# Three-layer graph propagation of user and item embeddings with sigmoid ratings

A Trainium2 kernel in raw Bass, and a series of changes to it. Each change is traced through the code, then its result is given.

The kernel sorts the graph's edges into chunks of 512, propagates the embeddings through three layers, and rates 1024 users against 12500 items. In each layer, 79 bodies of eight chunks build one-hot selections on the vector engine, form messages on the tensor and scalar engines, and scatter them from the GpSimd queue into rows of `posts` in DRAM. A second loop of 79 trips loads `posts` back through the two `got` buffers; the tensor engine sums eight units per buffer in PSUM, and the vector engine adds the sums into `new`. Counting semaphores order the engines, and several of them start at a positive count so that the first trips find their buffers free. The last phase multiplies the user and item embeddings in split form and applies a sigmoid with a per-user bias.

## The inputs

The reference program's inputs, by name, type and shape:

~~~text
r_users: int32 [1024]
L0_rec_emb_user: float32 [6250, 64]
L0_rec_emb_item: float32 [12500, 64]
L0_rec_bias_user: float32 [6250, 1]
L0_rec_bias_item: float32 [12500, 1]
L0_rec_mm_emb_user: float32 [6250, 16]
L0_rec_mm_emb_item: float32 [12500, 16]
L0_rec_graph_vals: float32 [250000]
L0_rec_graph_rows: int32 [250000]
L0_rec_graph_cols: int32 [250000]
~~~

## The kernel

This version passes the check below. Parts that the changes do not touch are left out, as marked.

~~~python
import itertools
from contextlib import ExitStack
import concourse.bass as bass
from concourse import mybir
FP32 = mybir.dt.float32
BF16 = mybir.dt.bfloat16
I32 = mybir.dt.int32
ALU = mybir.AluOpType
ACT = mybir.ActivationFunctionType
AX = mybir.AxisListType
P = 128
USERS, ITEMS, F, MINI = 6250, 12500, 64, 16
NODES = USERS + ITEMS
NNZ = 250000
BATCH = 1024
LAYERS = 3
TILES = -(-NODES // P)
LOG_N = 18
WIDE = (1 << LOG_N) // P
LOG_WIDE = LOG_N - 7
T = 1960
LAST_E = NNZ - (P - 1) * T
FILL_ROW = 255 * P
SENTINEL = -float(1 << 100)
SUPERS = -(-TILES // 2)
BLOCK = 4
CHUNK = P * BLOCK
RUNS = TILES + 2
PAD = BLOCK - 1
PER_SUPER = PAD * (RUNS - 1) + CHUNK - 1
REAL = -(-(NNZ + SUPERS * PER_SUPER) // CHUNK)
DUMMIES = REAL * CHUNK - NNZ
EXTRA = DUMMIES - SUPERS * PER_SUPER
NEVER = 1.0e6
HALF = 64
ROWS_M = 3 * HALF
MWIDE = 16 * ROWS_M
CHUNKS_M = 4 * ROWS_M
SKIP = CHUNKS_M - REAL
CH0 = SKIP // 8 * 8
CHUNKS = CHUNKS_M - CH0
BODIES = CHUNKS // 8
P0 = CH0 // 4
B_FIRST = (2 * HALF * 1024 - DUMMIES) // WIDE
B_EDGE = 2 * HALF * 1024 - DUMMIES - B_FIRST * WIDE
B_LEN = (HALF - B_FIRST) * WIDE
assert CH0 % 4 == 0 and BODIES * 8 == CHUNKS and 0 < B_EDGE < WIDE
PIECE_P = [(P0, HALF, HALF + P0), (HALF, 2 * HALF, 0), (2 * HALF, ROWS_M, 2 * HALF)]
UB = 64
MOST_BLOCKS = (NNZ + SUPERS * (PAD * TILES + PAD)) // BLOCK
UNITS = -(-(MOST_BLOCKS + TILES * (UB - 1)) // UB)
IU = 8
ITERS = -(-UNITS // IU)
ITERS += ITERS % 2
UNITS = ITERS * IU
UCOLS = -(-UNITS // P)
POSTS = UNITS * UB
ROW = BLOCK * F + BLOCK
HROW = ROW // 2
assert POSTS % P == 0 and (POSTS // P) % 4 == 0
HG = 14
HIST = T // HG
assert HIST * HG == T and HIST % 2 == 0
VALUES = TILES + 1
PASSES = [(k, [j for j in range(k - 1, -1, -1) if j >= 9] if k > LOG_WIDE else [],
           [j for j in range(k - 1, -1, -1) if j < 9 or k <= LOG_WIDE]) for k in range(1, LOG_N + 1)]
WITHIN = {7: 0, 8: 1, 2: 2, 3: 3, 4: 4, 5: 5, 6: 6, 0: 7, 1: 8, 9: 9, 10: 10}
UTILES = -(-USERS // P)
U_LANES = USERS - (UTILES - 1) * P
I_FIRST = UTILES * P - USERS
I_TILES = (NODES // P) - UTILES
I_LAST = NODES - (NODES // P) * P
PIECES = [(UTILES, UTILES + 12), (UTILES + 12, TILES), (0, UTILES)]
TOT_DONE = len(PIECES)
SPLIT = 21
SPLITS = TILES // SPLIT
assert SPLITS * SPLIT == TILES
PARTS = 3
XT = PARTS * F
NB = 500
MT = BATCH // P
def build(nc, users, emb_u, emb_i, bias_u, bias_i, mm_u, mm_i, vals, rows, cols, out):
    lanes_d = nc.dram_tensor("lanes_d", [1, CHUNKS_M * CHUNK], BF16)
    dummies_d = nc.dram_tensor("dummies_d", [1, B_LEN], I32)
    delta_d = nc.dram_tensor("delta_d", [1, SUPERS * RUNS], FP32)
    posts = nc.dram_tensor("posts", [POSTS + CHUNKS * P, ROW], FP32)
    bias_parts = nc.dram_tensor("bias_parts", [3, ITEMS], BF16)
    unit_map = nc.dram_tensor("unit_map", [P, UCOLS], I32)
    user_rows = nc.dram_tensor("user_rows", [P * UTILES, F], FP32)
    out_v = out.rearrange("(p m) n -> p m n", m=MT)
    posts_flat = posts.rearrange("r w -> (r w)")
    with ExitStack() as ctx:
        def sb(name, shape, dt):
            return ctx.enter_context(nc.sbuf_tensor(name, shape, dt))
        def sem(name):
            return ctx.enter_context(nc.semaphore(name))
# ... lines 97 to 123 left out
        def table(a, n, rows_=SUPERS):
            return total[0:rows_, a:a + n]
        W = RUNS + 1
# ... lines 127 to 146 left out
        hot = [ring[:, 2816 + s * CHUNK:2816 + (s + 1) * CHUNK].bitcast(BF16).rearrange("p (k e) -> p k e", k=2) for s in range(4)]
        msg = ring[:, 4864:4864 + 8 * ROW].rearrange("p (s w) -> p s w", w=ROW)
        vring = ring[:, 6944:6976].rearrange("p (h e) -> p h e", h=2)
        dring = ring[:, 6976:6984].bitcast(I32).rearrange("p (h e) -> p h e", h=2)
        drows = ring[:, 6984:6984 + 4 * RUNS].rearrange("p (s r) -> p s r", r=RUNS)
        picked = ring[:, 9040:9040 + 4 * RUNS].rearrange("p (s r) -> p s r", r=RUNS)
        found = ring[:, 7740:7748].rearrange("p (h e) -> p h e", h=2)
        rring = ring[:, 7756:7764].rearrange("p (h e) -> p h e", h=2)
        run_m = ring[:, 7764:7764 + CHUNKS]
        order_m = ring[:, 8400:8400 + CHUNKS]
        order_i = ring[:, 9040:9040 + CHUNKS].bitcast(I32)
        super_r = ring[0:1, 9680:9680 + CHUNKS].bitcast(I32)
        rest = [ring[:, s * SPLIT * F:(s + 1) * SPLIT * F].rearrange("p (t f) -> p t f", f=F) for s in range(2)]
        got = [ring[:, s * IU * HROW:(s + 1) * IU * HROW].rearrange("p (u w) -> p u w", w=HROW) for s in range(2)]
# ... lines 161 to 186 left out
        ones_f = sb("ones_f", [P, P], FP32)
        zeros = sb("zeros", [P, RUNS], FP32)
        wide_lane = sb("wide_lane", [P, P, 8], BF16)
        turn_i = sb("turn_i", [P, 8], I32)
        gray_i = sb("gray_i", [P, 1], I32)
        turn = sb("turn", [P, 8], FP32)
        back = sb("back", [P, 2], FP32)
        rank_i = sb("rank_i", [P, 2], I32)
        rank_f = sb("rank_f", [P, 2], FP32)
        edges = sb("edges", [P, 4], FP32)
        unit_no = sb("unit_no", [P, UCOLS], I32)
        unit_tile = sb("unit_tile", [P, UCOLS], FP32)
        unit_word = sb("unit_word", [P, UCOLS], I32)
        who = sb("who", [P, MT], I32)
        who_f = sb("who_f", [P, 4, MT], FP32)
        who_i = sb("who_i", [P, 4, MT], I32)
# ... lines 203 to 206 left out
        psum = ctx.enter_context(nc.psum_tensor("psum", [P, 8, 512], FP32))
# ... lines 208 to 251 left out
        s_xr = sem("s_xr")
        s_x2 = sem("s_x2")
        s_x3 = sem("s_x3")
        s_taken = sem("s_taken")
        s_clean = sem("s_clean")
        s_idx = [sem(f"s_idx{h}") for h in range(2)]
        s_drow = [sem(f"s_drow{c}") for c in range(4)]
        s_rring = sem("s_rring")
        s_placing = sem("s_placing")
        s_orders = sem("s_orders")
        s_lane = sem("s_lane")
        s_pace = sem("s_pace")
        s_sppace = sem("s_sppace")
        s_drused = sem("s_drused")
        s_ringed = sem("s_ringed")
# ... lines 267 to 304 left out
        def piece_of(n):
            return max(k + 1 for k, (a, b) in enumerate(PIECES) for _, t, m in batches[n] if t < b and a < t + m)
        def width(n):
            return sum(k for _, _, k in batches[n]) * P
        def pair(of, bit, way):
            at = WITHIN[bit] if way == 1 or bit < LOG_WIDE else bit - LOG_WIDE
            v = of[:, 0:WIDE].rearrange("p (a w c) -> p a w c", w=2, c=1 << at)
            return [v[:, :, 0, :]], [v[:, :, 1, :]]
        def merged(of, bit, way):
            if way == 2 and bit == 10:
                cuts = ((0, WIDE, WIDE // 2), (WIDE, MWIDE, HALF))
            elif way == 2:
                cuts = ((0, MWIDE, 512 if bit == 9 else 1 << (bit - LOG_WIDE)),)
            else:
                cuts = ((0, MWIDE, 1 << WITHIN[bit]),)
            views = [of[:, a:b].rearrange("p (a w c) -> p a w c", w=2, c=c) for a, b, c in cuts]
            return [v[:, :, 0, :] for v in views], [v[:, :, 1, :] for v in views]
        def group(of, g):
            if g == 2:
                return [of[:, WIDE:MWIDE].rearrange("p (k o s) -> p o k s", o=2, s=HALF)]
            return [of[:, 0:WIDE].rearrange("p (o k s) -> p o k s", o=2, s=P)[:, :, :, g * HALF:(g + 1) * HALF]]
        def by_row(of, p):
            if p == 2 * HALF:
                return of[:, WIDE:MWIDE].rearrange("p (k o s) -> p s o k", o=2, s=HALF)
            s, n = (HALF + P0, HALF - P0) if p == P0 else (0, HALF)
            return of[:, 0:WIDE].rearrange("p (o k s) -> p s o k", o=2, s=P)[:, s:s + n, :, :]
        MSTEPS_HIGH = [16, 15, 14, 13, 12, 11, 10, 9]
        MSTEPS_LOW = [8, 7, 6, 5, 4, 3, 2, 1, 0]
        TURNS = 2 * (LOG_N - LOG_WIDE)
        SORT_STEPS = sum(len(a) + len(b) for _, a, b in PASSES)
        KEY_SORTED = SORT_STEPS + 4 * TURNS
        KEY_M1 = KEY_SORTED + 6
        KEY_HIGH = KEY_M1 + 2 + len(MSTEPS_HIGH)
        KEY_M2 = KEY_HIGH + 6
        KEY_LOW = KEY_M2 + len(MSTEPS_LOW)
        KEY_M3 = KEY_LOW + 6
        LOAD_HIGH = SORT_STEPS + 2 + len(MSTEPS_HIGH)
        LOAD_LOW = LOAD_HIGH + len(MSTEPS_LOW)
# ... lines 343 to 348 left out
        AT_SORTED = (SORT_STEPS + TURNS) % 2
        AT_M1 = 1 - AT_SORTED
        AT_HIGH = (AT_M1 + 1 + len(MSTEPS_HIGH)) % 2
        AT_M2 = 1 - AT_HIGH
        AT_LOW = (AT_M2 + len(MSTEPS_LOW)) % 2
        AT_M3 = 1 - AT_LOW
        AHEADS = SORT_STEPS + 1 + len(MSTEPS_HIGH) + len(MSTEPS_LOW)
        block = ctx.enter_context(nc.Block())
        @block.sync
        def _(sp):
# ... lines 359 to 374 left out
            for a, b in ((0, per // 4), (per // 4, per // 2), (per // 2, 3 * per // 4), (3 * per // 4, per)):
                sp.dma_start(posts_v[:, a:b, :], blank.rearrange("p (o w) -> p o w", o=1).broadcast_to([P, b - a, 4 * ROW])).then_inc(s_zeroed, 16)
            sp.wait_ge(s_uword, 1)
            sp.dma_start(unit_map[:, :], unit_word[:, :]).then_inc(s_umap, 16)
            sp.wait_ge(s_umap, 16)
            sp.dma_start(unit_off[0:1, :], unit_map.rearrange("(o p) j -> o (p j)", o=1)).then_inc(s_uoff, 16)
            sp.wait_ge(s_delta, 1)
            sp.dma_start(delta_d.rearrange("o (c r) -> (o c) r", r=RUNS), delta).then_inc(s_deltad, 16)
            sp.wait_ge(s_dkeys, 2)
            sp.dma_start(dummies_d[0:1, 0:B_EDGE], edge_f.bitcast(I32)).then_inc(s_dkout, 16)
# ... lines 385 to 402 left out
            for layer in range(LAYERS):
                done = layer * CHUNKS
                sp.wait_ge(s_x3, (layer + 1) * SPLITS)
                with sp.Fori(0, BODIES) as i:
                    for h in range(2):
                        sp.wait_ge(s_hots, i * 8 + (done + h * 4 + 4))
                        sp.sem_inc(s_sppace, 1)
                        sp.dma_start(idx[h], lanes_d[0:1, bass.ds(i * (8 * CHUNK) + (CH0 + h * 4) * CHUNK, 4 * CHUNK)].broadcast_to([P, 4 * CHUNK])).then_inc(s_idx[h], 16)
                        if layer == 0:
                            _, at = nc.values_load_multi_w_load_instructions(
                                super_r[0:1, bass.ds(i * 8 + h * 4, 4)], engines=(mybir.EngineType.SP,), min_val=0,
                                max_val=(SUPERS - 1) * RUNS, skip_runtime_bounds_check_because="the chip clamps each above")
                            for c in range(4):
                                sp.wait_ge(s_drused, i * 8 + (h * 4 + c + 1))
                                sp.sem_inc(s_sppace, 1)
                                sp.dma_start(drows[:, c, :], delta_d[0:1, bass.ds(at[c], RUNS)].broadcast_to([P, RUNS])).then_inc(s_drow[c], 16)
                for h in range(2):
                    sp.wait_ge(s_scat[h], 64 * BODIES * (layer + 1))
                with sp.Fori(0, ITERS // 2) as i:
                    for s in range(2):
                        sp.wait_ge(s_p3, i * 4 + (layer * 2 * ITERS + 2 * s + 2))
                        sp.sem_inc(s_sppace, 1)
                        sp.wait_ge(s_spread, i * 2 + (layer * ITERS + s + 1))
                        sp.sem_inc(s_sppace, 1)
                        sp.dma_start(got[s], posts_flat[bass.ds(i * (2 * IU * UB * ROW) + s * IU * UB * ROW, IU * UB * ROW)].rearrange(
                            "(u p w) -> p u w", u=IU, w=HROW)).then_inc(s_got[s], 16)
            sp.wait_ge(s_tot, TOT_DONE)
            sp.dma_start(user_rows.rearrange("(p t) f -> p (t f)", p=P), total[:, 0:UTILES * F]).then_inc(s_urows, 16)
            sp.wait_ge(s_biasd, 48)
            sp.dma_start(items_3b[F:F + 3, :], bias_parts[:, :]).then_inc(s_biast, 16)
            with sp.Fori(0, ITEMS // NB) as j:
                for m in range(MT):
                    sp.wait_ge(s_sig, j * MT + (MT + m + 1))
                    sp.dma_start(out_v[:, m, bass.ds(j * NB, NB)], rated[:, m, :]).then_inc(s_out[m], 16)
            for m in range(MT):
                sp.wait_ge(s_out[m], 16 * (ITEMS // NB))
        @block.scalar
        def _(act):
# ... lines 441 to 446 left out
            def ahead():
                if steps:
                    act.wait_ge(s_load, steps)
                else:
                    act.wait_ge(s_vals, 32)
                    act.wait_ge(s_blank, 4)
                if turns:
                    act.wait_ge(s_lturn, 4 * turns)
                nc.scalar.activation(loads[1 - at][:, 0:WIDE], loads[at][:, 0:WIDE], ACT.Copy).then_inc(s_ahead, 1)
            def bring():
                act.wait_ge(s_load, steps)
                for b in range(4):
                    act.wait_ge(s_turned, 8 * turns + 4 + b + 1)
                    nc.scalar.activation(loads[1 - at][:, b * 512:(b + 1) * 512], psum[:, 4 + b, :],
                                         ACT.Copy).then_inc(s_lturn, 1)
# ... lines 462 to 474 left out
            for b in range(4):
                act.wait_ge(s_turned, TN_M1 + 6 + b + 1)
                nc.scalar.activation(loads[AT_M1][:, b * 512:(b + 1) * 512], psum[:, 6 + b % 2, :], ACT.Copy).then_inc(s_lturn, 1)
            def ahead_m(n, at):
                act.wait_ge(s_load, n)
                nc.scalar.activation(loads[1 - at], loads[at], ACT.Copy).then_inc(s_ahead, 1)
# ... lines 481 to 486 left out
            for b in range(6):
                act.wait_ge(s_turned, TN_M2 + 6 + b + 1)
                nc.scalar.activation(loads[AT_M2][:, b * 512:(b + 1) * 512], psum[:, 6 + b % 2, :], ACT.Copy).then_inc(s_lturn, 1)
            act.wait_ge(s_lturn, LT_M2)
            for n in range(len(MSTEPS_LOW)):
                ahead_m(LOAD_HIGH + n, (AT_M2 + n) % 2)
            act.wait_ge(s_load, LOAD_LOW)
            for b in range(6):
                act.wait_ge(s_turned, TN_M3 + 6 + b + 1)
                nc.scalar.activation(loads[AT_M3][:, b * 512:(b + 1) * 512], psum[:, 6 + b % 2, :], ACT.Copy).then_inc(s_lturn, 1)
            act.wait_ge(s_decoded, 1)
            act.wait_ge(s_x0, 1)
            act.wait_ge(s_zeroed, 64)
            def cast_one(layer, q):
                a, b = q * SPLIT, (q + 1) * SPLIT
                nc.scalar.activation(xparts[:, a:b, 0, :], new3[:, a:b, :], ACT.Copy).then_inc(s_x1, 1)
            def cast_two(layer, q):
                a, b = q * SPLIT, (q + 1) * SPLIT
                act.wait_ge(s_xr, layer * SPLITS + q + 1)
                nc.scalar.activation(xparts[:, a:b, 1, :], rest[q % 2], ACT.Copy).then_inc(s_x2, 1)
            for layer in range(LAYERS):
                done = layer * CHUNKS
                if layer:
                    act.wait_ge(s_add, layer * UNITS + 2 * IU)
                cast_one(layer, 0)
                for q in range(SPLITS):
# ... lines 513 to 515 left out
                with act.Fori(0, BODIES) as i:
                    for n in range(8):
                        h, c = n // 4, n % 4
                        if c == 0:
                            act.wait_ge(s_ringed, i * 2 + (layer * BODIES * 2 + h + 1))
                        act.wait_ge(s_sent, i * 8 + (done + n + 5))
                        for b in range(BLOCK):
# ... lines 523 to 538 left out
            def stage(n):
                act.wait_ge(s_tot, TOT_DONE - len(PIECES) + piece_of(n))
                if n >= 2:
                    act.wait_ge(s_it, n - 1)
                for q, t, k in batches[n]:
                    last = nc.scalar.activation(
                        istage[:, n % 2, q:q + k, :, :],
                        total[:, t * F:(t + k) * F].rearrange("p (t o f) -> p t o f", t=k, o=1).broadcast_to([P, k, 2, F]),
                        ACT.Copy, scale=1.0 / (LAYERS + 1))
                last.then_inc(s_stage, 1)
            def second(n):
                act.wait_ge(s_rest1, n + 1)
                w = width(n)
                if n >= 2:
                    act.wait_ge(s_placed, n - 1)
                nc.scalar.activation(part2[:, n % 2, 0:w], rest1[:, n % 2, 0:w], ACT.Copy).then_inc(s_part2, 1)
# ... lines 555 to 570 left out
            act.sem_inc(s_sig, MT)
            def rate(j, first):
                for m in range(MT):
                    act.wait_ge(s_rate, j * MT + (m + 1))
                    if not first:
                        act.wait_ge(s_out[m], j * 16)
                    nc.scalar.activation(rated[:, m, :], psum[:, m, 0:NB], ACT.Sigmoid,
                                         bias=who_bias[:, m:m + 1]).then_inc(s_sig, 1)
# ... lines 579 to 582 left out
        def _(pool):
            pool.iota(iota_i[:, :], pattern=[[1, RUNS]], base=0, channel_multiplier=0).then_inc(s_const, 1)
            pool.iota(lane_i[:, :], pattern=[[1, 1]], base=0, channel_multiplier=1).then_inc(s_const, 1)
            pool.iota(unit_no[:, :], pattern=[[1, UCOLS]], base=0, channel_multiplier=UCOLS).then_inc(s_const, 1)
            pool.iota(nom_i[:, 0:RUNS], pattern=[[PAD, RUNS]], base=0, channel_multiplier=PER_SUPER).then_inc(s_const, 1)
            pool.iota(nom_i[:, RUNS:RUNS + 1], pattern=[[1, 1]], base=PER_SUPER, channel_multiplier=PER_SUPER).then_inc(s_const, 1)
            pool.iota(each_i, pattern=[[1, PER_SUPER]], base=0, channel_multiplier=PER_SUPER).then_inc(s_const, 1)
            pool.iota(run_i.rearrange("p (r e) -> p r e", e=PAD), pattern=[[1, RUNS - 1], [0, PAD]], base=256,
# ... lines 591 to 593 left out
            pool.wait_ge(s_bkeys, 1)
            pool.iota(order_i, pattern=[[P, CHUNKS]], base=(CH0 - SKIP) * P, channel_multiplier=0).then_inc(s_orders, 1)
            pool.wait_ge(s_zeroed, 64)
            for layer in range(LAYERS):
# ... lines 598 to 601 left out
                with pool.Fori(0, BODIES) as i:
                    for n in range(8):
# ... lines 604 to 606 left out
                        pool.indirect_dma_start(
                            out=posts[:, :], out_offset=bass.IndirectOffsetOnAxis(ap=dring[:, h, c:c + 1], axis=0),
                            in_=msg[:, n, :], in_offset=None).then_inc(s_scat[h], 16)
                with pool.Fori(0, ITERS // 2) as i:
                    for s in range(2):
# ... lines 612 to 623 left out
            for m in range(MT):
                pool.indirect_dma_start(
                    out=who_bias[:, m:m + 1], out_offset=None, in_=bias_u[:, :],
                    in_offset=bass.IndirectOffsetOnAxis(ap=who_i[:, 0, m:m + 1], axis=0)).then_inc(s_whobias, 16)
            pool.wait_ge(s_urows, 16)
            for m in range(MT):
                pool.indirect_dma_start(
                    out=who_emb[:, m, :], out_offset=None, in_=user_rows[:, :],
                    in_offset=bass.IndirectOffsetOnAxis(ap=who_i[:, 3, m:m + 1], axis=0)).then_inc(s_uemb, 16)
        @block.vector
        def _(dve):
            chain = [0]
            def link(ins):
                chain[0] += 1
                ins.then_inc(s_dve, 1)
                dve.wait_ge(s_dve, chain[0])
# ... lines 640 to 657 left out
            link(nc.vector.tensor_scalar(rank_i[:, 1:2], lane_i[:, :], 3, 5, ALU.bitwise_and, ALU.logical_shift_left))
            nc.vector.tensor_scalar(ident[:, :], iota_l[:, :], lane_f[:, 0:1], None, ALU.is_equal)
            nc.vector.tensor_scalar(earlier[:, :], iota_l[:, 0:SUPERS], lane_f[:, 0:1], None, ALU.is_gt).then_inc(s_ready, 1)
            nc.vector.tensor_copy(wide_lane[:, :, :], iota_l[:, :].rearrange("p (l o) -> p l o", o=1).broadcast_to([P, P, 8]))
            nc.vector.tensor_scalar(lane_f[:, 1:2], lane_f[:, 0:1], float(P), None, ALU.add)
            nc.vector.tensor_scalar(late[:, :], lane_f[:, 0:1], float(SUPERS - 1), NEVER, ALU.is_equal, ALU.mult)
            nc.vector.tensor_scalar(edges[:, 0:1], lane_f[:, 0:1], 256.0, 256.0 + RUNS - 1, ALU.mult, ALU.add)
            nc.vector.tensor_copy(rank_f[:, :], rank_i[:, :])
            link(nc.vector.tensor_tensor(gray_i[:, :], gray_i[:, :], lane_i[:, :], ALU.bitwise_xor))
            for b in range(6):
                nc.vector.tensor_scalar(turn_i[:, b:b + 1], gray_i[:, :], b, 1, ALU.logical_shift_right, ALU.bitwise_and)
            nc.vector.tensor_scalar(turn_i[:, 6:7], lane_i[:, :], 6, 1, ALU.logical_shift_right, ALU.bitwise_and)
            link(nc.vector.tensor_scalar(turn_i[:, 7:8], lane_i[:, :], 1, None, ALU.bitwise_and))
            nc.vector.tensor_tensor(rank_f[:, 0:1], rank_f[:, 0:1], rank_f[:, 1:2], ALU.add)
            link(nc.vector.tensor_scalar(turn[:, :], turn_i[:, :], -2.0, 1.0, ALU.mult, ALU.add))
            nc.vector.tensor_scalar(back[:, 0:1], turn[:, 7:8], -1.0, None, ALU.mult)
# ... lines 674 to 679 left out
            link(nc.vector.tensor_copy(col_b, bits_b))
            def hot_group(i, s, first):
                if not first:
                    dve.wait_ge(s_hotused, i * 2 + (s - 1))
                of = [b[:, bass.ds(i * (2 * HG) + s * HG, HG)].rearrange("p (o c) -> p o c", o=1) for b in (col_b, row_b)]
                split = SUPERS * HG
                nc.vector.tensor_tensor(hots[s][:, 0:split].rearrange("p (v c) -> p v c", c=HG), of[0].broadcast_to([P, SUPERS, HG]),
                                        value_no[:, 0:SUPERS, :], ALU.is_equal)
                nc.vector.tensor_tensor(hots[s][:, split:split + VALUES * HG].rearrange("p (v c) -> p v c", c=HG), of[1].broadcast_to([P, VALUES, HG]),
                                        value_no[:, :, :], ALU.is_equal).then_inc(s_hot, 1)
# ... lines 690 to 710 left out
            small = mini.rearrange("p t (f o) -> p (t f) o", o=1)
            nc.vector.tensor_tensor(new4, new4, small.broadcast_to([P, TILES * MINI, F // MINI]), ALU.add).then_inc(s_x0, 1)
            dve.wait_ge(s_hotused, HIST)
            link(nc.vector.memset(incl, 0.0))
# ... lines 715 to 745 left out
            dve.wait_ge(s_perrow, 1)
            link(nc.vector.tensor_scalar(units_i, per_tile, float(UB - 1), None, ALU.add))
            link(nc.vector.tensor_scalar(units_i, units_i, UB.bit_length() - 1, None, ALU.logical_shift_right))
            link(nc.vector.tensor_copy(units, units_i))
            link(nc.vector.tensor_tensor_scan(upto, units, zeros[:, 0:TILES], 0.0, ALU.add, ALU.add))
            link(nc.vector.tensor_tensor(base, upto, units, ALU.subtract))
            nc.vector.memset(delta, float(POSTS + (SKIP - CH0) * P))
            link(nc.vector.scalar_tensor_tensor(blocks[:, 0:TILES], base[0:SUPERS, :], float(UB), ahead_p, ALU.mult, ALU.add))
            link(nc.vector.scalar_tensor_tensor(delta[:, 1:TILES + 1], start[:, 1:TILES + 1], -1.0 / BLOCK, blocks[:, 0:TILES], ALU.mult, ALU.add))
            dve.sem_inc(s_delta, 1)
            n_b = unit_no[:, :].rearrange("p (j o) -> p j o", o=1).broadcast_to([P, UCOLS, TILES])
            u_b = upto.rearrange("p (o t) -> p o t", o=1).broadcast_to([P, UCOLS, TILES])
            link(nc.vector.tensor_tensor(below, u_b, n_b, ALU.is_le))
            link(nc.vector.tensor_reduce(unit_tile[:, :], below, AX.X, ALU.add))
            nc.vector.tensor_scalar(unit_word[:, :], unit_tile[:, :], float(TILES - 1), float(F),
                                    ALU.min, ALU.mult).then_inc(s_uword, 1)
            dve.wait_ge(s_who, 16)
            link(nc.vector.tensor_copy(who_f[:, 0, :], who[:, :]))
# ... lines 764 to 768 left out
            nc.vector.scalar_tensor_tensor(who_i[:, 3, :], who_i[:, 1, :], float(UTILES), who_i[:, 2, :],
                                           ALU.mult, ALU.add).then_inc(s_whoidx, 1)
            dve.wait_ge(s_bias, 16)
            link(nc.vector.tensor_copy(bias_p[:, 0, :], bias_f[:, :]))
# ... lines 773 to 776 left out
            def flips(k):
# ... lines 778 to 792 left out
                else:
                    nc.vector.tensor_scalar(of, of, back[:, 1:2], None, ALU.mult).then_inc(s_flip, 1)
            def compare(n, keyed, low, high, low_to, high_to, mask, inplace=False):
                if n:
                    dve.wait_ge(s_key, keyed)
# ... lines 798 to 809 left out
            def follow(n, aheads, low_v, high_v, low_vto, high_vto, mask):
                dve.wait_ge(s_mask, n + 1)
                dve.wait_ge(s_ahead, aheads)
                for v, to, m in zip(high_v, low_vto, mask):
                    nc.vector.copy_predicated(to, m, v)
                for v, to, m in zip(low_v, high_vto, mask):
                    last = nc.vector.copy_predicated(to, m, v)
                last.then_inc(s_load, 1)
            def step(j, way):
                low, high = pair(keys[at], j, way)
                mask = [masks[steps % 2].rearrange("p (a c) -> p a c", c=low[0].shape[2])]
                compare(steps, steps + 4 * turns, low, high, *pair(keys[1 - at], j, way), mask)
                follow(steps, steps + 1, *pair(loads[at], j, way), *pair(loads[1 - at], j, way), mask)
            def bring():
                for b in range(4):
                    dve.wait_ge(s_turned, 8 * turns + b + 1)
                    nc.vector.tensor_copy(keys[1 - at][:, b * 512:(b + 1) * 512], psum[:, 4 + b, :]).then_inc(s_key, 1)
            dve.wait_ge(s_vals, 32)
            for k, second_way, first_way in PASSES:
# ... lines 829 to 849 left out
            for b in range(6):
                dve.wait_ge(s_turned, TN_M1 + b + 1)
                of, to = psum[:, 6 + b % 2, :], keys[AT_M1][:, b * 512:(b + 1) * 512]
                nc.vector.tensor_scalar(to, of, -1.0 if b < 4 else 1.0, None, ALU.mult).then_inc(s_key, 1)
            a, b = AT_M1, 1 - AT_M1
            n = SORT_STEPS
# ... lines 856 to 866 left out
            def merge(n, j, way, keyed, at):
                low, high = merged(keys[at], j, way)
                at_m = itertools.accumulate([0] + [v.shape[1] * v.shape[2] for v in low])
                mask = [mmasks[n % 2][:, a:a + v.shape[1] * v.shape[2]].rearrange("p (a c) -> p a c", c=v.shape[2])
                        for a, v in zip(at_m, low)]
                compare(n, keyed, low, high, *merged(keys[1 - at], j, way), mask)
                follow(n, n, *merged(loads[at], j, way), *merged(loads[1 - at], j, way), mask)
# ... lines 874 to 876 left out
            for b in range(6):
                dve.wait_ge(s_turned, TN_M2 + b + 1)
                nc.vector.tensor_copy(keys[AT_M2][:, b * 512:(b + 1) * 512], psum[:, 6 + b % 2, :]).then_inc(s_key, 1)
            for q, j in enumerate(MSTEPS_LOW):
                merge(n, j, 1, KEY_M2 + q, (AT_M2 + q) % 2)
# ... lines 882 to 885 left out
            for b in range(6):
                dve.wait_ge(s_turned, TN_M3 + b + 1)
                nc.vector.tensor_copy(keys[AT_M3][:, b * 512:(b + 1) * 512], psum[:, 6 + b % 2, :]).then_inc(s_key, 1)
            dve.wait_ge(s_key, KEY_M3)
            dve.wait_ge(s_lturn, LT_M3)
# ... lines 891 to 910 left out
            dve.wait_ge(s_orders, 1)
            nc.vector.tensor_scalar(order_m, order_i, rank_f[:, 0:1], None, ALU.add)
            nc.vector.memset(xparts[:, TILES, :, :], 0.0).then_inc(s_decoded, 1)
            dve.wait_ge(s_uoff, 16)
            dve.sem_inc(s_hots, 8)
            dve.sem_inc(s_drused, 4)
            dve.sem_inc(s_sent, 4)
            dve.sem_inc(s_msg, 8)
            dve.sem_inc(s_unit, 4)
            dve.sem_inc(s_add, 2 * IU)
            dve.sem_inc(s_p3, 4)
            dve.sem_inc(s_spread, 2)
            def keep_rest(layer, q):
                a, b = q * SPLIT, (q + 1) * SPLIT
                dve.wait_ge(s_x1, layer * SPLITS + q + 1)
                if q >= 2:
                    dve.wait_ge(s_x3, layer * SPLITS + q - 1)
                nc.vector.tensor_tensor(rest[q % 2], new3[:, a:b, :], xparts[:, a:b, 0, :], ALU.subtract).then_inc(s_xr, 1)
                if layer == 0:
                    nc.vector.tensor_copy(total3[:, a:b, :], new3[:, a:b, :]).then_inc(s_taken, 1)
                else:
                    nc.vector.tensor_tensor(total3[:, a:b, :], total3[:, a:b, :], new3[:, a:b, :], ALU.add).then_inc(s_taken, 1)
            def third_part(layer, q):
                a, b = q * SPLIT, (q + 1) * SPLIT
                dve.wait_ge(s_x2, layer * SPLITS + q + 1)
                dve.wait_ge(s_xr, layer * SPLITS + q + 1)
                nc.vector.tensor_tensor(xparts[:, a:b, 2, :], rest[q % 2], xparts[:, a:b, 1, :], ALU.subtract).then_inc(s_x3, 1)
            for layer in range(LAYERS):
                done = layer * CHUNKS
                dve.wait_ge(s_lanesd, 64)
                keep_rest(layer, 0)
                for q in range(SPLITS):
                    if q + 1 < SPLITS:
                        keep_rest(layer, q + 1)
                    third_part(layer, q)
                dve.wait_ge(s_x3, (layer + 1) * SPLITS)
                def send(i, first):
                    for h in range(2):
                        _, at_x = nc.values_load_multi_w_load_instructions(
                            super_x[0:1, bass.ds(i * 8 + h * 4, 4)], engines=(mybir.EngineType.DVE,), min_val=0,
                            max_val=(SUPERS - 1) * 2 * XT, skip_runtime_bounds_check_because="the chip clamps each above")
                        if layer == 0:
                            nc.vector.tensor_copy(rring[:, h, :], run_m[:, bass.ds(i * 8 + h * 4, 4)]).then_inc(s_rring, 1)
                        for c in range(4):
                            n = h * 4 + c
                            dve.wait_ge(s_sent, i * 8 + (done + n + 1))
                            nc.vector.tensor_copy(xt[c], xflat[:, bass.ds(at_x[c], 2 * XT)])
                            if c == 0:
                                dve.wait_ge(s_idx[h], i * 16 + (layer * BODIES + 1) * 16)
                            for k in range(2):
                                last = nc.vector.tensor_scalar(hot[c][:, k, :], idx[h][:, c * CHUNK:(c + 1) * CHUNK],
                                                               lane_f[:, k:k + 1], None, ALU.is_equal)
                            last.then_inc(s_hots, 1)
                            if layer == 0:
                                dve.wait_ge(s_drow[c], i * 32 + (h + 1) * 16)
                                if c == 0:
                                    dve.wait_ge(s_rring, i * 2 + (h + 1))
                                nc.vector.scalar_tensor_tensor(picked[:, c, :], iota_r[:, :], rring[:, h, c:c + 1], drows[:, c, :],
                                                               ALU.is_equal, ALU.mult, accum_out=found[:, h, c:c + 1]).then_inc(s_drused, 1)
                        dve.wait_ge(s_msg, i * 8 + (done + h * 4 + 4))
                        if not first:
                            dve.wait_ge(s_scat[h], i * 64 + layer * BODIES * 64)
                        if layer == 0:
                            dve.wait_ge(s_drused, i * 8 + (h * 4 + 8))
                            nc.vector.tensor_tensor(dring[:, h, :], found[:, h, :], order_m[:, bass.ds(i * 8 + h * 4, 4)], ALU.add).then_inc(s_placing, 1)
                            dve.wait_ge(s_placing, i * 2 + (h + 1))
                            nc.vector.tensor_copy(dest_m[:, bass.ds(i * 8 + h * 4, 4)], dring[:, h, :])
                        else:
                            nc.vector.tensor_copy(dring[:, h, :], dest_m[:, bass.ds(i * 8 + h * 4, 4)])
                        nc.vector.tensor_copy(msg[:, h * 4:h * 4 + 4, :].rearrange("p s (a w) -> p s a w", w=HROW)[:, :, :, 2 * F:HROW],
                                              lanes_m[:, bass.ds(i * 8 + h * 4, 4), :].rearrange("p s (a e) -> p s a e", e=2))
                        nc.vector.tensor_copy(vring[:, h, :].rearrange("p (s e) -> p s e", e=BLOCK),
                                              vals_m[:, bass.ds(i * 8 + h * 4, 4), :]).then_inc(s_ringed, 1)
                if layer == 0:
                    send(0, True)
                with dve.Fori(0 if layer else 1, BODIES) as i:
                    send(i, False)
                dve.wait_ge(s_clean, layer + 1)
                def spreads(i, s):
                    it = layer * ITERS + s
                    dve.wait_ge(s_got[s], i * 16 + (layer * ITERS // 2 + 1) * 16)
                    dve.wait_ge(s_unit, i * 4 + (layer * ITERS * 2 + 2 * s + 2))
                    nc.vector.tensor_copy(lanes_t[s].rearrange("p (u e) -> p u e", e=2), got[s][:, :, 2 * F:HROW]).then_inc(s_lane, 1)
                    dve.wait_ge(s_lane, i * 2 + (it + 1))
                    for q in range(2):
                        last = nc.vector.tensor_tensor(spread[s][:, q, :, :], lanes_t[s][:, q * 8:q * 8 + 8].rearrange("p (o g) -> p o g", o=1).broadcast_to([P, P, 8]),
                                                       wide_lane[:, :, :], ALU.is_equal)
                    last.then_inc(s_spread, 1)
                def adds(i, s, at_u):
                    it = layer * ITERS + s
                    for u in range(IU):
                        if u % 4 == 0:
                            dve.wait_ge(s_unit, i * 4 + (it * 2 + u // 4 + 5))
                        dve.wait_ge(s_add, i * (2 * IU) + (it * IU + u + 2 * IU))
                        tile = new[:, bass.ds(at_u[s * IU + u], F)]
                        nc.vector.tensor_tensor(tile, tile, psum[:, 2 * s + u // 4, u % 4 * F:(u % 4 + 1) * F], ALU.add).then_inc(s_add, 1)
                with dve.Fori(0, ITERS // 2) as i:
                    _, at_u = nc.values_load_multi_w_load_instructions(
                        unit_off[0:1, bass.ds(i * (2 * IU), 2 * IU)], engines=(mybir.EngineType.DVE,), min_val=0,
                        max_val=(TILES - 1) * F, skip_runtime_bounds_check_because="the chip clamps each to (TILES - 1) * F above")
                    for s in range(2):
                        spreads(i, s)
                    for s in range(2):
                        adds(i, s, at_u)
            dve.wait_ge(s_add, LAYERS * UNITS + 2 * IU)
            for a, b in PIECES:
                nc.vector.tensor_tensor(total[:, a * F:b * F], total[:, a * F:b * F], new[:, a * F:b * F],
                                        ALU.add).then_inc(s_tot, 1)
            dve.wait_ge(s_tot, TOT_DONE)
            nc.vector.memset(u3b[F:F + 3, :], 1.0)
            def third(n):
                dve.wait_ge(s_part2, n + 1)
                for c, a, w in columns[n]:
                    nc.vector.tensor_copy(items_12[F:P, a:a + w], part2[F:P, n % 2, c:c + w])
                    last = nc.vector.tensor_tensor(items_33[:, a:a + w], rest1[:, n % 2, c:c + w],
                                                   part2[:, n % 2, c:c + w], ALU.subtract)
                last.then_inc(s_part3, 1)
                dve.wait_ge(s_part3, n + 1)
                for c, a, w in columns[n]:
                    last = nc.vector.tensor_copy(items_3b[0:F, a:a + w], items_33[0:F, a:a + w])
                last.then_inc(s_placed, 1)
# ... lines 1032 to 1050 left out
        def _(pe):
# ... lines 1052 to 1062 left out
            pe.wait_ge(s_sums, 1)
            pe.matmul(above, earlier[0:SUPERS, :], incl[:, TILES - 1:TILES], start=True, stop=True).then_inc(s_above, 1)
            pe.wait_ge(s_blocks, 1)
            pe.matmul(ahead_p, earlier[0:SUPERS, :], blocks[:, 0:TILES], start=True, stop=True)
            pe.matmul(per_tile, ones_f[0:SUPERS, :], blocks[:, 0:TILES], start=True, stop=True).then_inc(s_perrow, 1)
            steps = turns = at = 0
            def carry():
# ... lines 1070 to 1093 left out
            def room(b, key_from, keyed, load_from):
                if b >= 2:
                    if b - 2 < keyed:
                        pe.wait_ge(s_key, key_from + b - 1)
                    else:
                        pe.wait_ge(s_lturn, load_from + b - 2 - keyed + 1)
            def flat_turn(of, b, q):
                n = 4 * b + q
                return of[:, n * P:(n + 1) * P]
# ... lines 1103 to 1136 left out
            for layer in range(LAYERS):
                done = layer * CHUNKS
                if layer:
                    pe.wait_ge(s_add, layer * UNITS + 2 * IU)
                else:
                    pe.wait_ge(s_lturn, LT_M3)
                    pe.wait_ge(s_decoded, 1)
                with pe.Fori(0, BODIES) as i:
                    for n in range(8):
# ... lines 1146 to 1154 left out
                        last.then_inc(s_sent, 1)
                pe.wait_ge(s_msg, done + CHUNKS + 8)
                with pe.Fori(0, ITERS // 2) as i:
                    for s in range(2):
                        it = layer * ITERS + s
                        pe.wait_ge(s_spread, i * 2 + (it + 3))
                        pe.wait_ge(s_add, i * (2 * IU) + (it * IU + IU))
                        for q in range(2):
                            pe.wait_ge(s_p3, i * 4 + (it * 2 + q + 5))
                            for u in range(4 * q, 4 * q + 4):
                                for e in range(2):
                                    g = 2 * u + e
                                    for x in range(PARTS):
                                        last = pe.matmul(psum[:, 2 * s + q, u % 4 * F:(u % 4 + 1) * F], spread[s][:, g // 8, :, g % 8],
                                                         pieces[s][x][:, u, e * F:(e + 1) * F],
                                                         start=(e == 0 and x == 0), stop=(e == 1 and x == PARTS - 1))
                            last.then_inc(s_unit, 1)
            for n in range(len(batches)):
                pe.wait_ge(s_stage, n + 1)
                if n >= 2:
# ... lines 1175 to 1187 left out
            with pe.Fori(0, ITEMS // NB) as j:
                cols_j = bass.ds(j * NB, NB)
                for m in range(MT):
# ... lines 1191 to 1195 left out
                    pe.matmul(of, u12[:, rows_m], items_33[:, cols_j], start=False, stop=False)
                    pe.matmul(of, u3b[0:F + 3, rows_m], items_3b[0:F + 3, cols_j], start=False, stop=True).then_inc(s_rate, 1)
_INS = ["r_users", "L0_rec_emb_user", "L0_rec_emb_item", "L0_rec_bias_user", "L0_rec_bias_item",
        "L0_rec_mm_emb_user", "L0_rec_mm_emb_item", "L0_rec_graph_vals", "L0_rec_graph_rows",
        "L0_rec_graph_cols"]
def kernel(**inputs):
# ... lines 1202 to 1207 left out
    for name in _INS:
# ... lines 1209 to 1212 left out
        args.append(nc.dram_tensor(name, a.shape, _mybir.dt.from_np(a.dtype), kind="ExternalInput").ap())
    args.append(nc.dram_tensor("out", (BATCH, ITEMS), _mybir.dt.float32, kind="ExternalOutput").ap())
# ... lines 1215 to 1218 left out
~~~

## The check

Each version is built for the chip and then run in the instruction-level simulator with its race detector on. The run must end, and the outputs must be finite and agree with the reference within bounds. A version can fail by a data race (a PSUM bank conflict among them), a semaphore race, a deadlock, NaN or inf, wrong values, a read of memory that it has not written, or a refusal by the build. The simulator fills memory that was never written with NaN and refuses most reads of bytes that still belong to an earlier tile.

## Change 1, to the kernel above

~~~diff
--- before.py
+++ after.py
@@ -83,7 +83,7 @@
     lanes_d = nc.dram_tensor("lanes_d", [1, CHUNKS_M * CHUNK], BF16)
     dummies_d = nc.dram_tensor("dummies_d", [1, B_LEN], I32)
     delta_d = nc.dram_tensor("delta_d", [1, SUPERS * RUNS], FP32)
-    posts = nc.dram_tensor("posts", [POSTS + CHUNKS * P, ROW], FP32)
+    posts = nc.dram_tensor("posts", [POSTS + P, ROW], FP32)
     bias_parts = nc.dram_tensor("bias_parts", [3, ITEMS], BF16)
     unit_map = nc.dram_tensor("unit_map", [P, UCOLS], I32)
     user_rows = nc.dram_tensor("user_rows", [P * UTILES, F], FP32)
@@ -151,6 +151,7 @@
         drows = ring[:, 6984:6984 + 4 * RUNS].rearrange("p (s r) -> p s r", r=RUNS)
         picked = ring[:, 9040:9040 + 4 * RUNS].rearrange("p (s r) -> p s r", r=RUNS)
         found = ring[:, 7740:7748].rearrange("p (h e) -> p h e", h=2)
+        placed = ring[:, 7748:7756].rearrange("p (h e) -> p h e", h=2)
         rring = ring[:, 7756:7764].rearrange("p (h e) -> p h e", h=2)
         run_m = ring[:, 7764:7764 + CHUNKS]
         order_m = ring[:, 8400:8400 + CHUNKS]
@@ -193,6 +194,7 @@
         back = sb("back", [P, 2], FP32)
         rank_i = sb("rank_i", [P, 2], I32)
         rank_f = sb("rank_f", [P, 2], FP32)
+        dump_f = sb("dump_f", [P, 1], FP32)
         edges = sb("edges", [P, 4], FP32)
         unit_no = sb("unit_no", [P, UCOLS], I32)
         unit_tile = sb("unit_tile", [P, UCOLS], FP32)
@@ -661,6 +663,7 @@
             nc.vector.tensor_copy(wide_lane[:, :, :], iota_l[:, :].rearrange("p (l o) -> p l o", o=1).broadcast_to([P, P, 8]))
             nc.vector.tensor_scalar(lane_f[:, 1:2], lane_f[:, 0:1], float(P), None, ALU.add)
             nc.vector.tensor_scalar(late[:, :], lane_f[:, 0:1], float(SUPERS - 1), NEVER, ALU.is_equal, ALU.mult)
+            nc.vector.tensor_scalar(dump_f[:, :], lane_f[:, 0:1], float(POSTS), None, ALU.add)
             nc.vector.tensor_scalar(edges[:, 0:1], lane_f[:, 0:1], 256.0, 256.0 + RUNS - 1, ALU.mult, ALU.add)
             nc.vector.tensor_copy(rank_f[:, :], rank_i[:, :])
             link(nc.vector.tensor_tensor(gray_i[:, :], gray_i[:, :], lane_i[:, :], ALU.bitwise_xor))
@@ -749,7 +752,7 @@
             link(nc.vector.tensor_copy(units, units_i))
             link(nc.vector.tensor_tensor_scan(upto, units, zeros[:, 0:TILES], 0.0, ALU.add, ALU.add))
             link(nc.vector.tensor_tensor(base, upto, units, ALU.subtract))
-            nc.vector.memset(delta, float(POSTS + (SKIP - CH0) * P))
+            nc.vector.memset(delta, NEVER)
             link(nc.vector.scalar_tensor_tensor(blocks[:, 0:TILES], base[0:SUPERS, :], float(UB), ahead_p, ALU.mult, ALU.add))
             link(nc.vector.scalar_tensor_tensor(delta[:, 1:TILES + 1], start[:, 1:TILES + 1], -1.0 / BLOCK, blocks[:, 0:TILES], ALU.mult, ALU.add))
             dve.sem_inc(s_delta, 1)
@@ -972,8 +975,10 @@
                             dve.wait_ge(s_scat[h], i * 64 + layer * BODIES * 64)
                         if layer == 0:
                             dve.wait_ge(s_drused, i * 8 + (h * 4 + 8))
-                            nc.vector.tensor_tensor(dring[:, h, :], found[:, h, :], order_m[:, bass.ds(i * 8 + h * 4, 4)], ALU.add).then_inc(s_placing, 1)
-                            dve.wait_ge(s_placing, i * 2 + (h + 1))
+                            nc.vector.tensor_tensor(placed[:, h, :], found[:, h, :], order_m[:, bass.ds(i * 8 + h * 4, 4)], ALU.add).then_inc(s_placing, 1)
+                            dve.wait_ge(s_placing, i * 4 + (2 * h + 1))
+                            nc.vector.tensor_scalar(dring[:, h, :], placed[:, h, :], dump_f[:, 0:1], None, ALU.min).then_inc(s_placing, 1)
+                            dve.wait_ge(s_placing, i * 4 + (2 * h + 2))
                             nc.vector.tensor_copy(dest_m[:, bass.ds(i * 8 + h * 4, 4)], dring[:, h, :])
                         else:
                             nc.vector.tensor_copy(dring[:, h, :], dest_m[:, bass.ds(i * 8 + h * 4, 4)])
@@ -1003,7 +1008,7 @@
                             dve.wait_ge(s_unit, i * 4 + (it * 2 + u // 4 + 5))
                         dve.wait_ge(s_add, i * (2 * IU) + (it * IU + u + 2 * IU))
                         tile = new[:, bass.ds(at_u[s * IU + u], F)]
-                        nc.vector.tensor_tensor(tile, tile, psum[:, 2 * s + u // 4, u % 4 * F:(u % 4 + 1) * F], ALU.add).then_inc(s_add, 1)
+                        nc.vector.tensor_tensor(tile, tile, psum[:, s, u * F:(u + 1) * F], ALU.add).then_inc(s_add, 1)
                 with dve.Fori(0, ITERS // 2) as i:
                     _, at_u = nc.values_load_multi_w_load_instructions(
                         unit_off[0:1, bass.ds(i * (2 * IU), 2 * IU)], engines=(mybir.EngineType.DVE,), min_val=0,
@@ -1165,7 +1170,7 @@
                                 for e in range(2):
                                     g = 2 * u + e
                                     for x in range(PARTS):
-                                        last = pe.matmul(psum[:, 2 * s + q, u % 4 * F:(u % 4 + 1) * F], spread[s][:, g // 8, :, g % 8],
+                                        last = pe.matmul(psum[:, s, u * F:(u + 1) * F], spread[s][:, g // 8, :, g % 8],
                                                          pieces[s][x][:, u, e * F:(e + 1) * F],
                                                          start=(e == 0 and x == 0), stop=(e == 1 and x == PARTS - 1))
                             last.then_inc(s_unit, 1)
~~~

The change shrinks `posts` to `POSTS + P` rows, clamps every scatter destination to its lane's `dump_f` row through `placed`, and moves each iteration's sums into the single bank `psum[:, s]`. Two things are to be checked: whether scatters that may be in flight together never write the same row of `posts`, and whether the tensor and vector engines never access one bank of `psum` at once.

`REAL` is 627 chunks, filled exactly by 250000 edges and 71024 `DUMMIES`, while `CHUNKS` is 632. `order_i` starts at `(CH0 - SKIP) * P` = -640, so the five surplus chunks come first, as n = 0 to 4 of body 0. They belong to no tile's run, so `found` takes a `delta` column that only the memset wrote, now `NEVER`. `placed` is then about 999360, and `ALU.min` turns it into `dump_f`, 80896 plus the lane. Scatters n = 0 and n = 1 both write rows 80896 to 81023.

Each adds 16 to `s_scat[0]`, whose printed waits step by 64, four scatters together. The Trainium skill's DMA page says that one queue or engine does not order two DMAs' writes, so these writes to `posts` race. The loads of `got[s]` end before row 80896, so this overlap alone would harm no result on a chip.

The bank is a second fault: `s_unit` releases `adds` after `q = 0` while `q = 1` writes the same `psum[:, s]`. SP loads `got[s]` for that loop only after all scatters, so `posts` fails first.

Verdict: it fails with a data race.

Result: the version failed with a data race.

~~~text
RaceCondition: Single-core race (core 0)
WRITE(posts) without proper synchronization with prior op WRITE(posts) that updates s_scat0 to 16, but this WRITE only waited on s_scat0 >= 0. Both are SDMA packets (numbered per (queue, engine) ring, over the whole run, in the order their producers registered them): prior is packet #0 on SWDGE queue 0 (qPoolDynamic) engine 0; current is packet #1 on SWDGE queue 0 (qPoolDynamic) engine 0: same ring (engine 0), but no packet from #0 up to (not including) #1 carries DMB or WB, and a bit on the later packet itself orders nothing before it. Remedy: DMB or WB on the earlier packet (or one between t [cut]
[cut]
~~~

## Change 2, to the kernel above

This one passes the check and is taken as given; a later change starts from it.

~~~diff
--- before.py
+++ after.py
@@ -421,7 +421,6 @@
                 with sp.Fori(0, ITERS // 2) as i:
                     for s in range(2):
                         sp.wait_ge(s_p3, i * 4 + (layer * 2 * ITERS + 2 * s + 2))
-                        sp.sem_inc(s_sppace, 1)
                         sp.wait_ge(s_spread, i * 2 + (layer * ITERS + s + 1))
                         sp.sem_inc(s_sppace, 1)
                         sp.dma_start(got[s], posts_flat[bass.ds(i * (2 * IU * UB * ROW) + s * IU * UB * ROW, IU * UB * ROW)].rearrange(
~~~

## Change 3, on top of change 2

~~~diff
--- before.py
+++ after.py
@@ -151,6 +151,7 @@
         drows = ring[:, 6984:6984 + 4 * RUNS].rearrange("p (s r) -> p s r", r=RUNS)
         picked = ring[:, 9040:9040 + 4 * RUNS].rearrange("p (s r) -> p s r", r=RUNS)
         found = ring[:, 7740:7748].rearrange("p (h e) -> p h e", h=2)
+        placed = ring[:, 7748:7756].rearrange("p (h e) -> p h e", h=2)
         rring = ring[:, 7756:7764].rearrange("p (h e) -> p h e", h=2)
         run_m = ring[:, 7764:7764 + CHUNKS]
         order_m = ring[:, 8400:8400 + CHUNKS]
@@ -193,6 +194,7 @@
         back = sb("back", [P, 2], FP32)
         rank_i = sb("rank_i", [P, 2], I32)
         rank_f = sb("rank_f", [P, 2], FP32)
+        dump_f = sb("dump_f", [P, 1], FP32)
         edges = sb("edges", [P, 4], FP32)
         unit_no = sb("unit_no", [P, UCOLS], I32)
         unit_tile = sb("unit_tile", [P, UCOLS], FP32)
@@ -255,7 +257,7 @@
         s_taken = sem("s_taken")
         s_clean = sem("s_clean")
         s_idx = [sem(f"s_idx{h}") for h in range(2)]
-        s_drow = [sem(f"s_drow{c}") for c in range(4)]
+        s_drow = sem("s_drow")
         s_rring = sem("s_rring")
         s_placing = sem("s_placing")
         s_orders = sem("s_orders")
@@ -415,9 +417,9 @@
                             for c in range(4):
                                 sp.wait_ge(s_drused, i * 8 + (h * 4 + c + 1))
                                 sp.sem_inc(s_sppace, 1)
-                                sp.dma_start(drows[:, c, :], delta_d[0:1, bass.ds(at[c], RUNS)].broadcast_to([P, RUNS])).then_inc(s_drow[c], 16)
+                                sp.dma_start(drows[:, c, :], delta_d[0:1, bass.ds(at[c], RUNS)].broadcast_to([P, RUNS])).then_inc(s_drow, 16)
                 for h in range(2):
-                    sp.wait_ge(s_scat[h], 64 * BODIES * (layer + 1))
+                    sp.wait_ge(s_scat[h], 64 * (BODIES * (layer + 1) + 1))
                 with sp.Fori(0, ITERS // 2) as i:
                     for s in range(2):
                         sp.wait_ge(s_p3, i * 4 + (layer * 2 * ITERS + 2 * s + 2))
@@ -915,6 +917,8 @@
             dve.sem_inc(s_drused, 4)
             dve.sem_inc(s_sent, 4)
             dve.sem_inc(s_msg, 8)
+            for h in range(2):
+                dve.sem_inc(s_scat[h], 64)
             dve.sem_inc(s_unit, 4)
             dve.sem_inc(s_add, 2 * IU)
             dve.sem_inc(s_p3, 4)
@@ -943,8 +947,9 @@
                         keep_rest(layer, q + 1)
                     third_part(layer, q)
                 dve.wait_ge(s_x3, (layer + 1) * SPLITS)
-                def send(i, first):
+                with dve.Fori(0, BODIES) as i:
                     for h in range(2):
+                        use = layer * BODIES * 2 + h + 1
                         _, at_x = nc.values_load_multi_w_load_instructions(
                             super_x[0:1, bass.ds(i * 8 + h * 4, 4)], engines=(mybir.EngineType.DVE,), min_val=0,
                             max_val=(SUPERS - 1) * 2 * XT, skip_runtime_bounds_check_because="the chip clamps each above")
@@ -961,18 +966,19 @@
                                                                lane_f[:, k:k + 1], None, ALU.is_equal)
                             last.then_inc(s_hots, 1)
                             if layer == 0:
-                                dve.wait_ge(s_drow[c], i * 32 + (h + 1) * 16)
+                                dve.wait_ge(s_drow, i * 128 + (n + 1) * 16)
                                 if c == 0:
                                     dve.wait_ge(s_rring, i * 2 + (h + 1))
                                 nc.vector.scalar_tensor_tensor(picked[:, c, :], iota_r[:, :], rring[:, h, c:c + 1], drows[:, c, :],
                                                                ALU.is_equal, ALU.mult, accum_out=found[:, h, c:c + 1]).then_inc(s_drused, 1)
                         dve.wait_ge(s_msg, i * 8 + (done + h * 4 + 4))
-                        if not first:
-                            dve.wait_ge(s_scat[h], i * 64 + layer * BODIES * 64)
+                        dve.wait_ge(s_scat[h], i * 64 + (layer * BODIES + 1) * 64)
                         if layer == 0:
                             dve.wait_ge(s_drused, i * 8 + (h * 4 + 8))
-                            nc.vector.tensor_tensor(dring[:, h, :], found[:, h, :], order_m[:, bass.ds(i * 8 + h * 4, 4)], ALU.add).then_inc(s_placing, 1)
-                            dve.wait_ge(s_placing, i * 2 + (h + 1))
+                            nc.vector.tensor_tensor(placed[:, h, :], found[:, h, :], order_m[:, bass.ds(i * 8 + h * 4, 4)], ALU.add).then_inc(s_placing, 1)
+                            dve.wait_ge(s_placing, i * 4 + (2 * h + 1))
+                            nc.vector.tensor_scalar(dring[:, h, :], placed[:, h, :], dump_f[:, 0:1], None, ALU.min).then_inc(s_placing, 1)
+                            dve.wait_ge(s_placing, i * 4 + (2 * h + 2))
                             nc.vector.tensor_copy(dest_m[:, bass.ds(i * 8 + h * 4, 4)], dring[:, h, :])
                         else:
                             nc.vector.tensor_copy(dring[:, h, :], dest_m[:, bass.ds(i * 8 + h * 4, 4)])
@@ -980,10 +986,6 @@
                                               lanes_m[:, bass.ds(i * 8 + h * 4, 4), :].rearrange("p s (a e) -> p s a e", e=2))
                         nc.vector.tensor_copy(vring[:, h, :].rearrange("p (s e) -> p s e", e=BLOCK),
                                               vals_m[:, bass.ds(i * 8 + h * 4, 4), :]).then_inc(s_ringed, 1)
-                if layer == 0:
-                    send(0, True)
-                with dve.Fori(0 if layer else 1, BODIES) as i:
-                    send(i, False)
                 dve.wait_ge(s_clean, layer + 1)
                 def spreads(i, s):
                     it = layer * ITERS + s
~~~

The change replaces the four `s_drow` semaphores by one, starts each `s_scat[h]` at 64 so that one loop covers all bodies, and clamps destinations by `dump_f` through `placed`. Two things are to be checked: whether each count awaited on `s_drow` proves that `drows[:, c, :]` has landed, and whether `dump_f` holds written values when the `ALU.min` reads it.

`dve.sem_inc(s_drused, 4)` runs before the layer loop, and in body 0 with h = 0 SP waits for `s_drused` at 1, 2, 3 and 4. The starting count meets all four, so the loads of `drows[:, 0, :]` to `drows[:, 3, :]` may be in flight together, each adding 16 to `s_drow`, 64 in all. DVE waits for `i * 128 + (n + 1) * 16`, which is 16 at n = 0.

The Trainium skill's DMA page says that a DMA's 16 comes from engines that finish independently, and that a later DMA's early engines can fill the count of an earlier one sharing its semaphore. Sixteen can therefore be reached while part of `drows[:, 0, :]` is missing, and the wait has several possible sources: a semaphore race.

`dump_f` is new in this diff, which only allocates it and reads it in `ALU.min`. Nothing writes it, so the minimum would read unwritten memory. That instruction follows all four values of c, while the ambiguous wait stands at c = 0, so the race on `s_drow` is met first.

Verdict: it fails with a semaphore race.

Result: the version failed with a semaphore race.

~~~text
SemaphoreRace: DVE (I-8132) waits for semaphore $145 s_drow >= 16, which can be met by SP (I-139) (incremented it to 16) and also by SP (I-158) (incremented it to 64): on hardware the wait may pass after either.
~~~

## Change 4, to the kernel above

~~~diff
--- before.py
+++ after.py
@@ -1003,7 +1003,7 @@
                             dve.wait_ge(s_unit, i * 4 + (it * 2 + u // 4 + 5))
                         dve.wait_ge(s_add, i * (2 * IU) + (it * IU + u + 2 * IU))
                         tile = new[:, bass.ds(at_u[s * IU + u], F)]
-                        nc.vector.tensor_tensor(tile, tile, psum[:, 2 * s + u // 4, u % 4 * F:(u % 4 + 1) * F], ALU.add).then_inc(s_add, 1)
+                        nc.vector.tensor_tensor(tile, tile, psum[:, s, u * F:(u + 1) * F], ALU.add).then_inc(s_add, 1)
                 with dve.Fori(0, ITERS // 2) as i:
                     _, at_u = nc.values_load_multi_w_load_instructions(
                         unit_off[0:1, bass.ds(i * (2 * IU), 2 * IU)], engines=(mybir.EngineType.DVE,), min_val=0,
@@ -1165,7 +1165,7 @@
                                 for e in range(2):
                                     g = 2 * u + e
                                     for x in range(PARTS):
-                                        last = pe.matmul(psum[:, 2 * s + q, u % 4 * F:(u % 4 + 1) * F], spread[s][:, g // 8, :, g % 8],
+                                        last = pe.matmul(psum[:, s, u * F:(u + 1) * F], spread[s][:, g // 8, :, g % 8],
                                                          pieces[s][x][:, u, e * F:(e + 1) * F],
                                                          start=(e == 0 and x == 0), stop=(e == 1 and x == PARTS - 1))
                             last.then_inc(s_unit, 1)
~~~

The change places all eight unit sums of an iteration in the one bank `psum[:, s]`, where they were split over banks `2 * s` and `2 * s + 1`. Two things are to be checked: whether each matmul with `start=True` leaves the finished sums in that bank intact, and whether the reads in `adds` never coincide with matmul writes to the same bank.

The sums occupy `u * F` to `(u + 1) * F`, 8 × 64 = 512 FP32 values, exactly one 2 KiB bank. Each u has six matmuls in a row, with `start=True` on the first only. The Trainium skill's PSUM page says that such a matmul clears the bank's written bits and not its data. Each sum is complete before the next u starts and is never accumulated into again, so the finished sums stay intact.

PE raises `s_unit` once per q, after 24 matmuls, from a start of 4. In layer 0 with i = 0 and s = 0, `adds` waits for 5 at u = 0, which `q = 0` alone satisfies; the wait for 6 comes only at u = 4. Between the two halves PE waits on `s_p3`, which `adds` does not raise; its wait on `s_add` stands ahead of both.

PE may therefore write u = 4 to 7 of `psum[:, 0]` while DVE reads u = 0 to 3 of that bank in all 128 partitions. That page makes this a collision even for disjoint columns, and the chip does not arbitrate.

Verdict: it fails with a data race.

Result: the version failed with a data race.

~~~text
PsumBankConflict: PSUM bank conflict (core 0): DVE READ(psum) and the earlier PE WRITE(psum) both use PSUM bank 0, partitions 0-31, and nothing orders them: the earlier instruction is PE instruction #17763 and engine DVE is only synchronized with PE instructions through #17740. Two engines may not access one 2048-byte PSUM bank within the same 32-partition quadrant at the same time, reads included and whether or not their bytes overlap (here partitions 0-127 on PE and 0-127 on DVE): the bank is one single-ported RAM per partition and the hardware does not arbitrate. On trn2 the NEFF runs to completion and NRT reports TRAINIUM_NC_ERROR_TYPE_PSUM_COLLISION (NRT_EXEC_COMPLETED_WITH_ERR, code 1004), a colliding read can return corrupted data and a colliding Activation or DVE write is mostly dropped; measured for every pairing of a PE write, an Activation read or write and a DVE read or write in one block, clean across quadrants and across banks. Order the two with a semaphore wait, or put them on different banks. (neuron-cc's scheduler fences such pairs, in a pass concourse does not run; Tile serializes the accesses to each PSUM bank.)
[cut]
~~~
